# A change to a kernel

A Trainium2 kernel in raw Bass. Each change is traced through the code before it is run; then its result is given, and at the end why.

## The inputs

From the reference program:

~~~python
kernel_name = 'mk_vit_tower_d1_tok_img1024_r4_4b0058'
~~~

The reference program's inputs, by name, type and shape:

~~~text
x: float32 [16, 64, 256, 4]
L0_tok_Wq_w: float32 [64, 64]
L0_tok_Wq_b: float32 [64]
L0_tok_Wk_w: float32 [64, 64]
L0_tok_Wk_b: float32 [64]
L0_tok_Wv_w: float32 [64, 64]
L0_tok_Wv_b: float32 [64]
L0_tok_w_bias: float32 [256, 256]
L0_tok_out_w: float32 [256, 256]
L0_tok_out_b: float32 [256]
L0_tok_ln_g: float32 [256]
L0_tok_ln_b: float32 [256]
L0_tok_local_mask: bool [256, 256]
L0_attn_Wq: float32 [256, 256]
L0_attn_Wk: float32 [256, 256]
L0_attn_Wv: float32 [256, 256]
L0_attn_norm_w: float32 [8, 32]
L0_attn_Wo: float32 [256, 256]
L0_attn_bo: float32 [256]
L0_attn_diff_weight: float32 []
L0_ffn_clip_x: float32 [1]
L0_ffn_clip_down: float32 [1]
L0_ffn_w_gate: float32 [704, 256]
L0_ffn_w_up: float32 [704, 256]
L0_ffn_w_down: float32 [256, 704]
~~~

## The kernel

This version passes the check below. Parts that the changes do not touch are left out, as marked.

~~~python
from contextlib import ExitStack
import concourse.bass as bass
from concourse import mybir
ALU = mybir.AluOpType
ACT = mybir.ActivationFunctionType
AX = mybir.AxisListType
F32 = mybir.dt.float32
BF16 = mybir.dt.bfloat16
U8 = mybir.dt.uint8
I32 = mybir.dt.int32
RMAX = bass.bass_isa.ReduceOp.max
P = 128
NB = 16
L = 256
E = 256
NT = L // P
NK = E // P
NH = 8
DH = E // NH
FH = DH // 2
HG = P // DH
NG = NH // HG
SLOTS = 2 * HG
UNITS = 8
I = 704
NI = (I + P - 1) // P
ROWS = [min(P, I - P * t) for t in range(NI)]
CH = 512
NC = NB * L // CH
TT = CH // P
EPS = 1e-5
EPS_RMS = 1.1920928955078125e-07
QMAX = 127.0
MAGIC = 12582912.0
PAIRS = [[(3, 1, 3), (1, 1, 2), (0, 1, 1)],
         [(0, 2, 3), (1, 2, 2), (5, 1, 1)]]
NPAIR = 6
SROWS = NPAIR * FH
KROWS = SROWS + 2
def slot(g, j):
    return j * NG + g
class Count:
    def __init__(self):
        self.n = 0
        self.k = None
        self.per = 0
    def take(self):
        self.n += 1
        return self.n - 1
    def value(self, n):
        return n if self.k is None else self.k * self.per + n
def at(b, per, off):
    k, c = b
    v = per * c + off
    assert v >= 0, (b, per, off)
    return v if k is None else k * (2 * per) + v
def atp(b, per):
    k, c = b
    v = per * (c // 2 + 1)
    return v if k is None else k * per + v
def back(b, d):
    return (b[0], b[1] - d)
def some(b):
    return b[0] is not None or 0 <= b[1] < NB
def first_of_all(b):
    return b[0] is None and b[1] == 0
def idx(b):
    k, c = b
    return c if k is None else k * 2 + c
FIRST, LAST = 5, 14
TAIL = 4
FILLS = [
    [("max", 2, 11), ("max", 2, 12), ("qkv", 0, 0), ("qkv", 0, 1)],
    [("qkv", 0, 2), ("qkv", 0, 3), ("max", 2, 13), ("max", 2, 14)],
    [("max", 2, 15), ("turn", 2, 1)],
    [],
# ... lines 77 to 81 left out
HEAD = [2, 2, 1, 0, 0, 0, 2, 2]
MIDDLE = [4, 4, 2, 0, 2, 2, 2, 2]
def ring_fills(t, ring):
    return [[(ring.take(), what, back(t, age), j) for what, age, j in fills if some(back(t, age))]
            for fills in FILLS]
def last_of(plan, s, what):
    return [n for n, w, _, _ in plan[s] if w == what][-1]
def schedule(eng, tick, chain=None, links=0):
    ring = Count()
    def peeled(first, end):
        for t in range(first, end):
            tick((None, t), ring_fills((None, t), ring), ring)
    peeled(0, FIRST)
    rounds = (LAST + 1 - FIRST) // 2
    start = ring.n
    for t in range(FIRST, FIRST + 2):
        ring_fills((None, t), ring)
    ring.per = ring.n - start
    ring.n = start
    if chain:
        chain_start, chain.per = chain.n, 2 * links
    with eng.Fori(0, rounds) as k:
        ring.k = k
        if chain:
            chain.k = k
        for t in range(FIRST, FIRST + 2):
            tick((k, t), ring_fills((k, t), ring), ring)
        ring.k = None
        if chain:
            chain.k = None
            assert chain.n == chain_start + chain.per, (chain.n - chain_start, chain.per)
            chain.n = chain_start + rounds * chain.per
    ring.n = start + rounds * ring.per
    peeled(LAST + 1, NB + TAIL)
def build(nc, xt, xn, wa, ba, ob, wbt, maskt, outw, lng, lnb, wq, wk, wv, wo, nw, bo, dwt,
          clipx, clipd, wg, wu, wd, out):
    scr = nc.dram_tensor("split_scratch", [2, 2, P, NPAIR, NG * L], BF16, kind="Internal").ap()
    with ExitStack() as keep:
        def sem(name):
            return keep.enter_context(nc.semaphore(name))
        def kept(name, shape, dt=F32):
            return keep.enter_context(nc.sbuf_tensor(name, shape, dt))
# ... lines 124 to 132 left out
        sdb = kept("sdb", [P, E])
        swd = kept("swd", [P, NK])
        W = {n: sem(n + "_weights_loaded") for n in "mixer bias out_b out_w norm wo qkv".split()}
# ... lines 136 to 138 left out
        S = {n: sem(n) for n in """k_exp q_exp ekv_ready numden_done y_ready yT_done yT_copied out_done
# ... lines 140 to 146 left out
        def stand(eng):
            eng.sem_inc(s_passed, 1)
# ... lines 149 to 151 left out
        with ExitStack() as work:
            def sb(name, shape, dt=F32):
                return work.enter_context(nc.sbuf_tensor(name, shape, dt))
            def ps(name, shape, dt=F32):
                return work.enter_context(nc.psum_tensor(name, shape, dt))
# ... lines 157 to 219 left out
            ex = ps("ex", [P, 2, 512])
# ... lines 221 to 223 left out
            qt = [ex[:, 0].bitcast(BF16), ex[:, 1].bitcast(BF16), osum[:, 0].bitcast(BF16), osum[:, 1].bitcast(BF16)]
            sdp = ex[:, 0]
            s_id = sem("identities_ready")
            s_wq = sem("ffn_weights_quantised")
            s_wt = sem("ffn_weights_turned")
            s_wc = [sem("ffn_turned_copied_even"), sem("ffn_turned_copied_odd")]
            s_inv = sem("ffn_weight_scales_ready")
            s_mg = sem("ffn_weights_rounded")
            s_fv = sem("ffn_weights_vector_chain")
            s_ew = sem("ew_product_ready")
            s_sd = sem("down_scale_diagonal")
            s_sp = sem("down_scale_spread")
            order = (2, 0, 1)
            tiles = [[(t, r) for t, r in enumerate(ROWS)], [(t, r) for t, r in enumerate(ROWS)],
                     [(t, P) for t in range(NK)]]
            turns = []
            for t in range(NI):
                for k in range(NK):
                    turns.append((2, quoted[2][:, k, t * P:t * P + ROWS[t]], P, ROWS[t],
                                  wdt[0:ROWS[t], t, k * P:(k + 1) * P]))
            for n, wt in ((0, wgt), (1, wut)):
                for t in range(NI):
                    for k in range(NK):
                        turns.append((n, quoted[n][0:ROWS[t], t, k * P:(k + 1) * P], ROWS[t], P,
                                      wt[:, k, t * P:t * P + ROWS[t]]))
            with nc.Block() as block:
                @block.sync
                def _(sp):
                    def rows(w):
                        return w.rearrange("(k p) e -> p k e", p=P)
                    def every(v, n):
                        return bass.AP(v.tensor, v.offset, [[0, P], [1, n]])
                    sp.dma_start(xts[:, 0], xt[0].rearrange("(k p) l -> p k l", p=P)).then_inc(s_xt[0], 16)
                    sp.dma_start(was[:], wa).then_inc(W["mixer"], 16)
# ... lines 258 to 277 left out
                    def load_x(b):
                        par = b[1] % 2
                        if some(back(b, 2)):
                            sp.wait_ge(S["k_exp"], at(back(b, 2), 1, 1))
                            sp.wait_ge(S["h0_ready"], at(back(b, 2), 1, 1))
                            stand(sp)
                        sp.dma_start(xts[:, par], xt[bass.ds(idx(b), 1)].rearrange("o (k p) l -> p (o k) l", p=P)
                                     ).then_inc(s_xt[par], 16)
                        sp.dma_start(xns[:, par], xn[bass.ds(idx(b), 1)].rearrange("o (k p) l -> p (o k) l", p=P)
                                     ).then_inc(s_xn[par], 16)
                    def write_parts(b):
                        par = b[1] % 2
                        for side in range(2):
                            for part, ready in enumerate(("qk_high", "qk_middle", "qk_split")):
                                first, step, n = PAIRS[side][part]
                                sp.wait_ge(S[ready], at(b, 2, side + 1))
                                sp.dma_start(scr[par, side, :, first:first + step * (n - 1) + 1:step, :],
                                             spl[:, side, part, :].unsqueeze(1).broadcast_to([P, n, NG * L])
                                             ).then_inc(S["scratch_written"], 16)
                    def load_stacks(b):
                        par = b[1] % 2
                        sp.wait_ge(S["scratch_written"], at(b, 96, 96))
                        stand(sp)
                        if some(back(b, 2)):
                            sp.wait_ge(S["scores_done"], at(back(b, 2), 16, 16))
                        for g in range(NG):
                            for side, dst in ((0, qst), (1, kst)):
                                sp.dma_start(dst[0:SROWS, par, g:NG * SLOTS:NG, :],
                                             scr[par, side, :, :, g * L:(g + 1) * L].rearrange("(j f) n q -> (f n) j q", f=FH)
                                             ).then_inc(s_stack[g][par], 16)
                    def max_row(b, g):
                        par = b[1] % 2
                        for part in range(2):
                            sp.dma_start(qst[SROWS + part:SROWS + part + 1, par, g:NG * SLOTS:NG, :],
                                         mrow[0:SLOTS, g, part, :]).then_inc(s_mrow[g][par], 16)
# ... lines 313 to 327 left out
                def _(pe):
                    def mm(o, a, b, start=True, stop=True):
                        return nc.tensor.matmul(o, a, b, start=start, stop=stop)
                    def turn(o, a):
                        return nc.tensor.transpose(o, a, ident[:])
                    def turn_weights(m):
                        for n in range(m * NI * NK, (m + 1) * NI * NK):
                            _, src, rows, cols, dst = turns[n]
                            if n % (NI * NK) == 0:
                                pe.wait_ge(s_wq, m + 1)
                            if n >= 4:
                                pe.wait_ge(s_wc[n % 2], (n - 4) // 2 + 1)
                            nc.tensor.transpose(qt[n % 4][0:cols, 0:rows], src, identh[0:rows, 0:rows]).then_inc(s_wt, 1)
                    def spread_scales():
                        pe.wait_ge(s_sd, 1)
                        pe.wait_ge(s_wc[0], len(turns) // 2)
                        for k in range(NK):
                            last = nc.tensor.matmul(sdp[:, k * P:(k + 1) * P], onesp, sdt[:, k, :],
                                                    start=True, stop=True)
                        last.then_inc(s_sp, 1)
                    def fill(ring, n, what, b, j):
                        bank = n % 2
                        par = b[1] % 2
                        if what == "turn":
# ... lines 352 to 355 left out
                            last.then_inc(S["ring_filled"], 1)
                            return
                        if n >= 2:
                            pe.wait_ge(S["ring_drained"], ring.value(n - 1))
# ... lines 360 to 368 left out
                        else:
                            h, t = j // 2, j % 2
                            if j == 0:
                                pe.wait_ge(s_xt[par], atp(b, 16))
                                if first_of_all(b):
                                    pe.wait_ge(W["mixer"], 32)
                            last = mm(rg[:, bank, 0:384], xts[:, par, h, t * P:(t + 1) * P], was[:])
                        last.then_inc(S["ring_filled"], 1)
                    def scores(b, u):
                        par = b[1] % 2
                        g, i, kt = u // 4, u // 2 % 2, u % 2
                        if u % 4 == 0:
                            pe.wait_ge(s_mrow[g][par], atp(b, 32))
                        for half in range(2):
                            if b[0] is not None or 16 * b[1] + 2 * u + half - 1 > 0:
                                pe.wait_ge(S["exp_done"], at(b, 16, 2 * u + half - 1))
                            for j in range(2):
                                m = slot(g, (2 * half + j) * 2 + i)
                                last = mm(ex[:, half, j * L:(j + 1) * L],
                                          kst[0:KROWS, par, m, kt * P:(kt + 1) * P],
                                          qst[0:KROWS, par, m, :])
                            last.then_inc(S["scores_done"], 1)
                    def attend(b, u):
                        par = b[1] % 2
                        g, i, kt = u // 4, u // 2 % 2, u % 2
                        pe.wait_ge(S["exp_done"], at(b, 16, 2 * u + 2))
                        if u == 0:
                            pe.wait_ge(S["v_copied"], at(b, 1, 1))
                        if u % 4 == 0 and (b[0] is not None or 2 * b[1] + g > 0):
                            pe.wait_ge(S["combined"], at(b, 2, g))
                        for h in range(HG):
                            c = (g * HG + h) * DH
                            mm(osum[h * DH:(h + 1) * DH, 0, i * L:(i + 1) * L], vs[:, par, kt, c:c + DH],
                               pr[:, u % 2, h, :], kt == 0, kt == 1)
                        for h in range(HG):
                            last = mm(osum[h * DH:(h + 1) * DH, 1, i * L:(i + 1) * L], ones[:],
                                      pr[:, u % 2, h, :], kt == 0, kt == 1)
                        last.then_inc(S["av_done"], 1)
                    def project(bank, acts, weights, s):
                        for t in range(NT):
                            for k in range(NK):
                                last = mm(gen[:, bank, t * E:(t + 1) * E], acts[:, k, t * P:(t + 1) * P],
                                          weights[:, k, :], k == 0, k == NK - 1)
                        last.then_inc(s, 1)
                    def turn_tokens(bank, src, s):
                        for k in range(NK):
                            for t in range(NT):
                                last = turn(gen[:, bank, k * L + t * P:k * L + (t + 1) * P],
                                            src[:, t, k * P:(k + 1) * P])
                        last.then_inc(s, 1)
                    def tick(t, plan, ring):
                        b1, bg, b2, b3, b4 = t, back(t, 1), back(t, 2), back(t, 3), back(t, 4)
                        for s in range(8):
# ... lines 422 to 427 left out
                            if s == 1 and some(bg):
                                pe.wait_ge(S["x1T_copied"], at(bg, 1, 1))
                                if first_of_all(bg):
                                    pe.wait_ge(W["qkv"], 48)
                                for side, w in ((0, wqs), (1, wks)):
# ... lines 433 to 442 left out
                            if s == 2 and some(b1):
                                if some(bg):
                                    pe.wait_ge(S["qk_rest"], at(bg, 2, 2))
                                pe.wait_ge(S["ekv_ready"], at(b1, 1, 1))
                                if first_of_all(b1):
                                    pe.wait_ge(s_ewt, 1)
                                for q in range(NT):
# ... lines 450 to 458 left out
                            if s == 4 and some(b1):
                                pe.wait_ge(S["y_ready"], at(b1, 2, 2))
                                if first_of_all(b1):
                                    pe.wait_ge(s_id, 7)
                                turn_tokens(0, yy, S["yT_done"])
                            if s == 4 and some(b4):
                                pe.wait_ge(S["x2_ready"], at(b4, 1, 1))
                                if not some(b1) and some(bg):
                                    pe.wait_ge(S["qk_rest"], at(bg, 2, 2))
                                turn_tokens(1, x2, S["x2T_done"])
                            if s == 5 and some(b1):
                                pe.wait_ge(S["yT_copied"], at(b1, 1, 1))
                                if first_of_all(b1):
                                    pe.wait_ge(W["out_w"], 16)
                                project(0, yt, ows, S["out_done"])
                                if first_of_all(b1):
                                    for m in range(3):
                                        turn_weights(m)
                                    spread_scales()
                            if s == 5 and some(b3):
                                pe.wait_ge(S["combined"], at(b3, 2, 2))
                                if some(b4):
                                    pe.wait_ge(S["x2T_copied"], at(b4, 1, 1))
                                else:
                                    pe.wait_ge(S["y_ready"], at(b1, 2, 2))
                                for k in range(NK):
                                    for q in range(NT):
                                        last = turn(gen[:, 1, q * E + k * P:q * E + (k + 1) * P],
                                                    ot[:, b3[1] % 2, k, q * P:(q + 1) * P])
                                last.then_inc(S["oT_done"], 1)
                            if not (s == 2 and some(b1)):
                                for f in fl[head:MIDDLE[s]]:
                                    fill(ring, *f)
                            if s == 7 and some(bg):
                                if some(b1):
                                    pe.wait_ge(S["h0_ready"], at(b1, 1, 1))
                                else:
                                    pe.wait_ge(S["qk_rest"], at(bg, 2, 2))
                                project(0, x1t, wvs, S["v_done"])
                            if s == 0:
                                if some(b3):
                                    attend(b3, 7)
                            elif s != 4 and some(b2):
                                attend(b2, s - 1)
                            for f in fl[MIDDLE[s]:]:
                                fill(ring, *f)
                            if s == 0 and some(bg):
                                pe.wait_ge(S["x1_ready"], at(bg, 1, 1))
                                if some(b2):
                                    pe.wait_ge(S["v_copied"], at(b2, 1, 1))
                                turn_tokens(0, x1, S["x1T_done"])
                            if s == 5 and some(b3):
                                pe.wait_ge(S["squared"], at(b3, 2, 2))
                                if first_of_all(b3):
                                    pe.wait_ge(s_wo, 1)
                                project(1, ot[:, b3[1] % 2], wos, S["wo_done"])
                    schedule(pe, tick)
                @block.scalar
                def _(act):
                    def round_weights(m):
                        n = order[m]
                        act.wait_ge(s_id, 7)
                        act.wait_ge(s_inv, m + 1)
                        for t, r in tiles[n]:
                            last = nc.scalar.activation(raw[n][0:r, t, :], raw[n][0:r, t, :], ACT.Identity,
                                                        bias=magicp[0:r, :], scale=winv[0:r, n, t:t + 1])
                        last.then_inc(s_mg, 1)
                    def copies(m):
                        for n in range(m * NI * NK + 1, (m + 1) * NI * NK, 2):
                            _, _, rows, cols, dst = turns[n]
                            act.wait_ge(s_wt, n + 1)
                            nc.scalar.activation(dst, qt[n % 4][0:cols, 0:rows], ACT.Copy).then_inc(s_wc[1], 1)
                    def normalise(which, dst, src, s):
                        for i in range(NT):
                            last = nc.scalar.activation(dst[:, i, :], src[i], ACT.Identity,
                                                        bias=shift[:, which, i:i + 1],
                                                        scale=rst[:, which, i:i + 1])
                        last.then_inc(s, 1)
                    def tick(t, plan, ring):
                        b1, bg, b2, b3, b4 = t, back(t, 1), back(t, 2), back(t, 3), back(t, 4)
                        for s in range(8):
                            if some(b2):
                                for half in range(2):
                                    act.wait_ge(S["scores_done"], at(b2, 16, 2 * s + half + 1))
                                    if half == 0 and (b2[0] is not None or 8 * b2[1] + s - 1 > 0):
                                        act.wait_ge(S["av_done"], at(b2, 8, s - 1))
                                    nc.scalar.activation(pr[:, s % 2, 2 * half:2 * half + 2, :], ex[:, half, :],
# ... lines 546 to 550 left out
                            if s == 1 and some(b1):
                                act.wait_ge(S["ring_drained"], ring.value(last_of(plan, 1, "qkv")) + 1)
                                if first_of_all(b1):
                                    act.wait_ge(s_ew, 1)
                                    nc.scalar.activation(ewt[:], ewt[:], ACT.Exp).then_inc(s_ewt, 1)
# ... lines 556 to 559 left out
                                nc.scalar.activation(eq[:], kvq[:, 2], ACT.Exp, scale=-1.0).then_inc(S["q_exp"], 1)
                                if first_of_all(b1):
                                    round_weights(0)
                                    round_weights(1)
# ... lines 564 to 578 left out
                                    act.wait_ge(S["amax_ready"], at(back(b4, 1), 1, 1))
                                    stand(act)
                                h3 = hall[:, bass.ds(idx(b4), 1)].rearrange("p o t e -> p (o t) e")
                                normalise(2, x2, [h3[:, i, :] for i in range(NT)], S["x2_ready"])
                            if s == 4 and some(b1):
                                act.wait_ge(S["yT_done"], at(b1, 1, 1))
                                if some(bg):
                                    act.wait_ge(S["out_done"], at(bg, 1, 1))
                                nc.scalar.activation(yt[:], gen[:, 0, :], ACT.Copy).then_inc(S["yT_copied"], 1)
                                if first_of_all(b1):
                                    round_weights(2)
                            if s == 4 and some(b4):
                                act.wait_ge(S["x2T_done"], at(b4, 1, 1))
                                nc.scalar.activation(x2t[:, :, bass.ds(idx(b4) * L, L)], gen[:, 1, :], ACT.Copy
                                                     ).then_inc(S["x2T_copied"], 1)
                            if s == 5 and some(b3):
                                act.wait_ge(S["oT_done"], at(b3, 1, 1))
                                if some(back(b3, 1)):
                                    act.wait_ge(S["meansq_read"], at(back(b3, 1), 1, 1))
# ... lines 598 to 601 left out
                            if s == 6 and some(b1):
                                act.wait_ge(S["ln_rstd"], at(b1, 1, 1))
                                normalise(0, hw, [hw[:, i, :] for i in range(NT)], S["xhat_ready"])
                                if first_of_all(b1):
                                    copies(0)
                            if s == 7 and some(bg):
                                act.wait_ge(S["v_done"], at(bg, 1, 1))
                                if some(b3):
                                    act.wait_ge(S["av_done"], at(b3, 8, 8))
                                nc.scalar.activation(vs[:, bg[1] % 2], gen[:, 0, :], ACT.Copy
                                                     ).then_inc(S["v_copied"], 1)
                            if s == 7 and some(b1):
                                act.wait_ge(S["ln2_rstd"], at(b1, 1, 1))
                                if some(bg):
                                    act.wait_ge(S["x1T_done"], at(bg, 1, 1))
                                normalise(1, x1, [h1[:, i, :] for i in range(NT)], S["x1_ready"])
                                if first_of_all(b1):
                                    copies(1)
                                    copies(2)
                    schedule(act, tick)
                @block.vector
                def _(ve):
                    chain = Count()
                    done = [0]
                    def wlink(ins):
                        done[0] += 1
                        ins.then_inc(s_fv, 1)
                        ve.wait_ge(s_fv, done[0])
                    def weight_scales(m):
                        n = order[m]
                        ve.wait_ge(s_wf[n], 16 if n == 2 else 32)
                        for t, r in tiles[n]:
                            last = nc.vector.tensor_reduce(wmax[0:r, n, t:t + 1], raw[n][0:r, t, :], AX.X,
                                                           ALU.max, apply_absolute_value=True)
                        wlink(last)
                        dst = swd[:] if n == 2 else sgu[:, n, :]
                        wlink(nc.vector.tensor_scalar(dst, wmax[:, n, 0:len(tiles[n])], 1.0 / QMAX, None, ALU.mult))
                        nc.vector.reciprocal(winv[:, n, 0:len(tiles[n])], dst).then_inc(s_inv, 1)
                    def clamp_weights(m):
                        n = order[m]
                        ve.wait_ge(s_mg, m + 1)
                        for t, r in tiles[n]:
                            last = nc.vector.tensor_scalar(raw[n][0:r, t, :], raw[n][0:r, t, :],
                                                           MAGIC - QMAX - 1.0, MAGIC + QMAX, ALU.max, ALU.min)
                        wlink(last)
                        for t, r in tiles[n]:
                            last = nc.vector.tensor_scalar(quoted[n][0:r, t, :], raw[n][0:r, t, :],
                                                           MAGIC, None, ALU.subtract)
                        last.then_inc(s_wq, 1)
                    def copy(n):
                        _, _, rows, cols, dst = turns[n]
                        ve.wait_ge(s_wt, n + 1)
                        nc.vector.tensor_copy(dst, qt[n % 4][0:cols, 0:rows]).then_inc(s_wc[0], 1)
                    def copies(m):
                        for n in range(m * NI * NK, (m + 1) * NI * NK, 2):
                            copy(n)
                    def scale_wo():
                        ve.wait_ge(W["wo"], 64)
                        nc.vector.tensor_scalar(dwb[:, 1:2], dwb[:, 0:1], -1.0, None, ALU.mult)
                        wlink(nc.vector.tensor_scalar(dwb[:, 2:3], dwb[:, 0:1], -1.0, 1.0, ALU.mult, ALU.add))
                        for k in range(NK):
                            nc.vector.tensor_scalar(wos[:, k, :], wos[:, k, :], nws[:, k:k + 1], dwb[:, 2:3],
                                                    ALU.mult, ALU.mult)
                        nc.vector.tensor_scalar(bob[:], bob[:], dwb[:, 2:3], None, ALU.mult).then_inc(s_wo, 1)
                    def spread_scales():
                        ve.wait_ge(s_id, 4)
                        for k in range(NK):
                            last = nc.vector.tensor_scalar(sdt[:, k, :], ident[:], swd[:, k:k + 1], None, ALU.mult)
                        last.then_inc(s_sd, 1)
                    def link(ins):
                        n = chain.take()
                        ins.then_inc(S["vector_chain"], 1)
                        ve.wait_ge(S["vector_chain"], chain.value(n) + 1)
                    def stats(which, src, s):
                        for i in range(NT):
                            last = nc.vector.bn_stats(bst[:, which, i, :], src[i])
                        link(last)
                        stand(ve)
                        for i in range(NT):
                            last = nc.vector.bn_aggr(mv[:, which, i, :], bst[:, which, i, :])
                        link(last)
                        nc.vector.tensor_scalar(shift[:, which, :], mv[:, which, :, 0], -1.0, None, ALU.mult)
                        nc.vector.tensor_scalar(var[:, which, :], mv[:, which, :, 1], EPS, None,
                                                ALU.add).then_inc(s, 1)
                    def drain(ring, n, what, b, j):
                        bank = n % 2
                        par = b[1] % 2
                        ve.wait_ge(S["ring_filled"], ring.value(n) + 1)
                        if what == "turn":
                            if some(back(b, 1)):
                                ve.wait_ge(s_mrow[j][(b[1] + 1) % 2], atp(back(b, 1), 32))
                            link(nc.vector.tensor_copy(mrow[0:SLOTS, j, 0, :], rg[0:SLOTS, bank, 0:L]))
                            last = nc.vector.tensor_tensor(mrow[0:SLOTS, j, 1, :], rg[0:SLOTS, bank, 0:L],
                                                           mrow[0:SLOTS, j, 0, :], ALU.subtract)
                        elif what == "max":
                            g, t, pair = j // 8, j // 4 % 2, j % 4
                            c = g * SLOTS + pair * 2
                            last = nc.vector.tensor_reduce(nm[:, par, t, c:c + 2],
                                                           rg[:, bank, :].rearrange("p (s k) -> p s k", s=2),
                                                           AX.X, ALU.max, negate=True)
                        else:
                            h, t = j // 2, j % 2
                            if j == 0 and some(back(b, 1)):
                                ve.wait_ge(S["ekv_ready"], at(back(b, 1), 1, 1))
                                ve.wait_ge(S["q_exp"], at(back(b, 1), 1, 1))
                            last = nc.vector.tensor_tensor(
                                kvq[:, :, t, h * P:(h + 1) * P], rg[:, bank, 0:384].rearrange("p (w c) -> p w c", w=3),
                                bas[:].rearrange("p (w c) -> p w c", w=3), ALU.add)
                        last.then_inc(S["ring_drained"], 1)
                    def combine(b, g):
                        ve.wait_ge(S["av_done"], at(b, 8, 4 * g + 4))
                        link(nc.vector.transpose(st[:], osum[:, 1, :]))
                        link(nc.vector.reciprocal(sr[:], st[:].rearrange("p (n c) -> p n c", c=DH)[:, :, 0]))
                        link(nc.vector.transpose(rr[:], sr[:].unsqueeze(2).broadcast_to([P, 16, DH])))
                        link(nc.vector.tensor_tensor(tt[:], osum[:, 0, :], rr[:], ALU.mult))
                        if some(back(b, 2)):
                            ve.wait_ge(S["wo_done"], at(back(b, 2), 1, 1))
                        nc.vector.scalar_tensor_tensor(ot[:, b[1] % 2, g, :], tt[:, L:2 * L], dwb[:, 1:2], tt[:, 0:L],
                                                       ALU.mult, ALU.add).then_inc(S["combined"], 1)
                    def tick(t, plan, ring):
# ... lines 722 to 724 left out
                        for s in range(8):
# ... lines 726 to 732 left out
                                    ve.wait_ge(S["qk_high"], at(bg, 2, side + 1))
                                    if side == 0 and some(b2):
                                        ve.wait_ge(S["qk_split"], at(b2, 2, 2))
                                    nc.vector.tensor_tensor(rest[:, side, :], gen[:, side, :], spl[:, side, 0, :],
                                                            ALU.subtract).then_inc(S["qk_rest"], 1)
                            if s == 3 and some(b1):
                                if first_of_all(b1):
                                    weight_scales(0)
                                    weight_scales(1)
                                ve.wait_ge(S["q_exp"], at(b1, 1, 1))
                                for q in range(NT):
                                    ve.wait_ge(S["numden_done"], at(b1, 2, q + 1))
                                    link(nc.vector.scalar_tensor_tensor(yw[:, q, :], eq[:, q, :], 1.0,
                                                                        gen[:, q, E:2 * E], ALU.add, ALU.mult))
                                    link(nc.vector.reciprocal(yw[:, q, :], yw[:, q, :]))
                                    if q == 0 and some(bg):
                                        ve.wait_ge(S["yT_done"], at(bg, 1, 1))
                                    nc.vector.tensor_tensor(yy[:, q, :], gen[:, q, 0:E], yw[:, q, :], ALU.mult
                                                            ).then_inc(S["y_ready"], 1)
                            if s == 4 and first_of_all(b1):
                                clamp_weights(0)
                                weight_scales(2)
                                clamp_weights(1)
                                scale_wo()
                            if s == 4 and some(b2):
                                combine(b2, 0)
                            if s == 7 and some(b1):
                                ve.wait_ge(S["h1_ready"], at(b1, 1, 1))
                                stats(1, [h1[:, i, :] for i in range(NT)], S["ln2_stats"])
                                if first_of_all(b1):
                                    copies(1)
                                    copies(2)
                                    ve.wait_ge(s_sp, 1)
                                    nc.vector.tensor_copy(sdb[:], sdp[:, 0:E])
                            for f in plan[s][head:]:
                                drain(ring, *f)
                            if s == 0 and some(b4):
                                ve.wait_ge(S["wo_done"], at(b4, 1, 1))
                                ve.wait_ge(S["rms_ready"], at(b4, 1, 1))
                                ve.wait_ge(S["h1_kept"], at(b4, 1, 1))
                                for i in range(NT):
                                    last = nc.vector.scalar_tensor_tensor(
                                        h3[:, i, :], gen[:, 1, i * E:(i + 1) * E], rms[:, i:i + 1], h3[:, i, :],
# ... lines 776 to 786 left out
                            if s == 5 and some(b1):
                                ve.wait_ge(S["out_done"], at(b1, 1, 1))
                                ve.wait_ge(S["xnb_ready"], at(b1, 1, 1))
                                nc.vector.tensor_tensor(hw[:], gen[:, 0, :].rearrange("p (t e) -> p t e", t=NT),
                                                        xns[:, b1[1] % 2], ALU.add).then_inc(S["h0_ready"], 1)
                                ve.wait_ge(S["h0_ready"], at(b1, 1, 1))
                                stats(0, [hw[:, i, :] for i in range(NT)], S["ln_stats"])
                                if first_of_all(b1):
                                    spread_scales()
                                    clamp_weights(2)
                                    copies(0)
                    nc.vector.memset(ones[:], 1.0)
                    nc.vector.memset(expo[:], -0.5)
                    wlink(nc.vector.memset(wmax, 1.0))
                    ve.wait_ge(W["bias"], 32)
                    nc.vector.tensor_tensor(ewt[:], ewt[:], msk[:].bitcast(U8), ALU.mult).then_inc(s_ew, 1)
                    schedule(ve, tick, chain, 2 * NT + 3 * 2 + NG * 4 + NG)
                @block.gpsimd
                def _(pool):
                    nc.gpsimd.memset(ident[:], 0.0).then_inc(s_id, 1)
# ... lines 807 to 818 left out
                    def power(dst, src, s):
                        nc.gpsimd.tensor_tensor(dst, src, expo[:], ALU.pow).then_inc(s, 1)
                    def every(v):
                        return v.unsqueeze(1).broadcast_to([P, NT, E])
                    def scales(which, b, powered, s):
                        power(rst[:, which, :], var[:, which, :], powered)
                        pool.wait_ge(powered, at(b, 1, 1))
                        nc.gpsimd.tensor_tensor(shift[:, which, :], shift[:, which, :], rst[:, which, :], ALU.mult
                                                ).then_inc(s, 1)
                    def tick(t, plan, ring):
                        b1, bg, b3, b4 = t, back(t, 1), back(t, 3), back(t, 4)
                        if some(b1):
                            par = b1[1] % 2
                            pool.wait_ge(s_xn[par], atp(b1, 16))
                            if first_of_all(b1):
                                pool.wait_ge(W["out_b"], 16)
                            nc.gpsimd.tensor_tensor(xns[:, par], xns[:, par], every(obb[:]), ALU.add
# ... lines 836 to 876 left out
        with ExitStack() as ffn:
            def sb(name, shape, dt=F32):
                return ffn.enter_context(nc.sbuf_tensor(name, shape, dt))
# ... lines 880 to 895 left out
            gup = ffn.enter_context(nc.psum_tensor("gup", [P, 3, 2, 512], F32))
            F = {n: sem("ffn_" + n) for n in """clip_loaded clip_exp constants inverse_ready top_ready top_spread scale_ready
                x_magic xq_clamped xq_ready gate_done up_done silu_done
                ups_ready even_ready odd_ready hid_max chain""".split()}
            def ntile(c, t):
                return c * NI + t
            def of(c, t):
                if t < 0:
                    c, t = c - 1, t + NI
                return c * (NI // 2) + t // 2 + 1
            def made(eng, c, t):
                eng.wait_ge(F["odd_ready" if t % 2 else "even_ready"], of(c, t))
            def chunks(eng, chunk):
                chunk(0, True, False)
                with eng.Fori(1, NC - 1) as c:
                    chunk(c, False, False)
                chunk(NC - 1, False, True)
            with nc.Block() as block:
                @block.sync
                def _(sp):
                    for j, c in enumerate((clipx, clipd)):
                        sp.dma_start(clip[:, j:j + 1], bass.AP(c.tensor, c.offset, [[0, P], [1, 1]])
                                     ).then_inc(F["clip_loaded"], 16)
# ... lines 919 to 924 left out
                    def spread(j):
                        pool.wait_ge(F["top_ready"], j + 1)
                        nc.gpsimd.partition_all_reduce(top[:, j, 1:2], top[:, j, 0:1], P, RMAX
                                                       ).then_inc(F["top_spread"], 1)
                    def chunk(c, first, last):
                        for t in range(1, NI, 2):
                            r = ROWS[t]
                            pool.wait_ge(F["ups_ready"], of(c, t))
                            nc.gpsimd.tensor_tensor(hid[0:r, t, bass.ds(c * CH, CH)], ups[0:r, t // 2, :],
                                                    sil[0:r, t % 3, :], ALU.mult).then_inc(F["odd_ready"], 1)
# ... lines 935 to 944 left out
                    def magic_of(c):
                        v = x2t[:, :, bass.ds(c * CH, CH)]
                        nc.scalar.activation(v, v, ACT.Identity, bias=magic[:], scale=inv[:, 0:1]
                                             ).then_inc(F["x_magic"], 1)
# ... lines 949 to 968 left out
                def _(ve):
                    done = [0]
                    def link(ins):
                        done[0] += 1
                        ins.then_inc(F["chain"], 1)
                        ve.wait_ge(F["chain"], done[0])
                    def scale_of(j):
                        ve.wait_ge(F["top_spread"], j + 1)
                        link(nc.vector.tensor_scalar(scl[:, j:j + 1], top[:, j, 1:2], sig[:, j:j + 1],
                                                     1.0 / QMAX, ALU.mult, ALU.mult))
                        nc.vector.reciprocal(inv[:, j:j + 1], scl[:, j:j + 1]).then_inc(F["inverse_ready"], 1)
# ... lines 980 to 984 left out
                    scale_of(0)
                    nc.vector.tensor_scalar(sga[:], sgu[:], scl[:, 0:1], None, ALU.mult).then_inc(F["scale_ready"], 1)
                    def quantise(c):
                        v = x2t[:, :, bass.ds(c * CH, CH)]
                        ve.wait_ge(F["x_magic"], c + 1)
                        nc.vector.tensor_scalar(v, v, MAGIC - QMAX - 1.0, MAGIC + QMAX, ALU.max, ALU.min
                                                ).then_inc(F["xq_clamped"], 1)
                        ve.wait_ge(F["xq_clamped"], c + 1)
                        nc.vector.tensor_scalar(xq[:, :, bass.ds(c * CH, CH)], v, MAGIC, None, ALU.subtract
                                                ).then_inc(F["xq_ready"], 1)
                    def largest(c, half):
                        t = half * NI // 2
                        made(ve, c, t + NI // 2 - 2)
                        made(ve, c, t + NI // 2 - 1)
                        nc.vector.tensor_reduce(hmx[:, half, bass.ds(c, 1)],
                                                hid[:, t:t + NI // 2, bass.ds(c * CH, CH)], AX.XY, ALU.max,
                                                apply_absolute_value=True).then_inc(F["hid_max"], 1)
                    def chunk(c, first, last):
                        for t in range(0, NI, 2):
                            r = ROWS[t]
                            ve.wait_ge(F["up_done"], ntile(c, t) + 1)
                            ve.wait_ge(F["silu_done"], ntile(c, t) + 1)
                            nc.vector.scalar_tensor_tensor(hid[0:r, t, bass.ds(c * CH, CH)], gup[0:r, t % 3, 1, :],
                                                           sga[0:r, 1, t:t + 1], sil[0:r, t % 3, :],
                                                           ALU.mult, ALU.mult).then_inc(F["even_ready"], 1)
                            if t == 0 and not last:
                                quantise(c + 1)
                            if t > 0 and not first:
                                largest(c - 1, t // 2 - 1)
# ... lines 1014 to 1021 left out
                    scale_of(1)
                    nc.vector.tensor_scalar(sda[:], sdb[:], scl[:, 1:2], None, ALU.mult).then_inc(F["scale_ready"], 1)
                @block.tensor
                def _(pe):
# ... lines 1026 to 1044 left out
            D = {n: sem("down_" + n) for n in """magic first_clamp hq_ready done scaled out_ready""".split()}
# ... lines 1046 to 1048 left out
            dn = ffn.enter_context(nc.psum_tensor("dn", [P, 2, 512], F32))
            dnb = [dn, gup[:, 0]]
            def pairs(eng, chunk):
                for j in range(2):
                    chunk(j, j, True)
                with eng.Fori(1, NC // 2) as k:
                    for j in range(2):
                        chunk(k * 2 + j, j, False)
            with nc.Block() as block:
                @block.scalar
                def _(act):
                    act.wait_ge(F["inverse_ready"], 2)
                    def chunk(c):
                        v = hid[:, :, bass.ds(c * CH, CH)]
                        nc.scalar.activation(v, v, ACT.Identity, bias=magic[:], scale=inv[:, 1:2]
                                             ).then_inc(D["magic"], 1)
                    with act.Fori(0, NC) as c:
                        chunk(c)
                @block.vector
                def _(ve):
                    def quantise(c, par, first):
                        ve.wait_ge(D["magic"], c + 1)
                        if not first:
                            ve.wait_ge(D["done"], c - 1)
                        nc.vector.tensor_scalar(hq[:, par], hid[:, :, bass.ds(c * CH, CH)], MAGIC - QMAX - 1.0, MAGIC,
                                                ALU.max, ALU.subtract).then_inc(D["first_clamp"], 1)
                        ve.wait_ge(D["first_clamp"], c + 1)
                        nc.vector.tensor_scalar(hq[:, par], hq[:, par], QMAX, None, ALU.min).then_inc(D["hq_ready"], 1)
                    def scale(c, par, before):
                        ve.wait_ge(D["done"], c + 1)
                        if before is not None:
                            ve.wait_ge(s_outp[par], before * 16)
                        nc.vector.tensor_tensor(ob[:, par], dnb[par].rearrange("p n (t e) -> p (n t) e", e=E),
                                                sda[:].unsqueeze(1).broadcast_to([P, TT, E]), ALU.mult
                                                ).then_inc(D["scaled"], 1)
# ... lines 1084 to 1098 left out
                    def chunk(c, par, first):
                        pe.wait_ge(D["hq_ready"], c + 1)
                        if not first:
                            pe.wait_ge(D["scaled"], c - 1)
                        for q in range(TT):
                            for t in range(NI):
                                r = ROWS[t]
                                last = nc.tensor.matmul(dnb[par][:, q // 2, (q % 2) * E:(q % 2 + 1) * E],
                                                        hq[0:r, par, t, q * P:(q + 1) * P], wdt[0:r, t, :],
                                                        start=t == 0, stop=t == NI - 1)
                        last.then_inc(D["done"], 1)
                    pairs(pe, chunk)
                @block.gpsimd
                def _(pool):
                    def chunk(c, par, first):
                        pool.wait_ge(D["scaled"], c + 1)
                        nc.gpsimd.tensor_tensor(ob[:, par], ob[:, par], hrows[:, bass.ds(c * TT, TT), :], ALU.add
                                                ).then_inc(D["out_ready"], 1)
                    pairs(pool, chunk)
                @block.sync
                def _(sp):
                    def chunk(c, par, first):
                        sp.wait_ge(D["out_ready"], c + 1)
                        stand(sp)
                        sp.dma_start(orows[:, bass.ds(c * TT, TT), :], ob[:, par]).then_inc(s_outp[par], 16)
                    pairs(sp, chunk)
                    for par in range(2):
                        sp.wait_ge(s_outp[par], NC // 2 * 16)
def kernel(**inputs):
# ... lines 1128 to 1134 left out
    F_ = x.shape[1]
# ... lines 1136 to 1154 left out
    args = [nc.dram_tensor(n, v.shape, mybir.dt.from_np(v.dtype), kind="ExternalInput").ap()
            for n, v in arrays.items()]
    args.append(nc.dram_tensor("out_h", (NB * L, E), F32, kind="ExternalOutput").ap())
# ... lines 1158 to 1161 left out
~~~

## The check

Each version is built for the chip and then run in the instruction-level simulator with its race detector on. The run must end, and the outputs must be finite and agree with the reference within bounds. A version can fail by a data race, a semaphore race, a deadlock, NaN or inf, wrong values, a read of memory that it has not written, or a refusal by the build. The simulator fills memory that was never written with NaN and refuses most reads of bytes that still belong to an earlier tile.

## Change 1, to the kernel above

~~~diff
--- before.py
+++ after.py
@@ -64,6 +64,8 @@
     return b[0] is not None or 0 <= b[1] < NB
 def first_of_all(b):
     return b[0] is None and b[1] == 0
+def second(b):
+    return b[0] is None and b[1] == 1
 def idx(b):
     k, c = b
     return c if k is None else k * 2 + c
@@ -472,9 +474,8 @@
                                     pe.wait_ge(W["out_w"], 16)
                                 project(0, yt, ows, S["out_done"])
                                 if first_of_all(b1):
-                                    for m in range(3):
-                                        turn_weights(m)
-                                    spread_scales()
+                                    turn_weights(0)
+                                    turn_weights(1)
                             if s == 5 and some(b3):
                                 pe.wait_ge(S["combined"], at(b3, 2, 2))
                                 if some(b4):
@@ -495,6 +496,9 @@
                                 else:
                                     pe.wait_ge(S["qk_rest"], at(bg, 2, 2))
                                 project(0, x1t, wvs, S["v_done"])
+                                if second(b1):
+                                    turn_weights(2)
+                                    spread_scales()
                             if s == 0:
                                 if some(b3):
                                     attend(b3, 7)
@@ -585,7 +589,7 @@
                                 if some(bg):
                                     act.wait_ge(S["out_done"], at(bg, 1, 1))
                                 nc.scalar.activation(yt[:], gen[:, 0, :], ACT.Copy).then_inc(S["yT_copied"], 1)
-                                if first_of_all(b1):
+                                if second(b1):
                                     round_weights(2)
                             if s == 4 and some(b4):
                                 act.wait_ge(S["x2T_done"], at(b4, 1, 1))
@@ -617,6 +621,7 @@
                                 normalise(1, x1, [h1[:, i, :] for i in range(NT)], S["x1_ready"])
                                 if first_of_all(b1):
                                     copies(1)
+                                if second(b1):
                                     copies(2)
                     schedule(act, tick)
                 @block.vector
@@ -739,6 +744,8 @@
                                 if first_of_all(b1):
                                     weight_scales(0)
                                     weight_scales(1)
+                                if second(b1):
+                                    weight_scales(2)
                                 ve.wait_ge(S["q_exp"], at(b1, 1, 1))
                                 for q in range(NT):
                                     ve.wait_ge(S["numden_done"], at(b1, 2, q + 1))
@@ -751,8 +758,6 @@
                                                             ).then_inc(S["y_ready"], 1)
                             if s == 4 and first_of_all(b1):
                                 clamp_weights(0)
-                                weight_scales(2)
-                                clamp_weights(1)
                                 scale_wo()
                             if s == 4 and some(b2):
                                 combine(b2, 0)
@@ -761,6 +766,7 @@
                                 stats(1, [h1[:, i, :] for i in range(NT)], S["ln2_stats"])
                                 if first_of_all(b1):
                                     copies(1)
+                                if second(b1):
                                     copies(2)
                                     ve.wait_ge(s_sp, 1)
                                     nc.vector.tensor_copy(sdb[:], sdp[:, 0:E])
@@ -793,8 +799,10 @@
                                 stats(0, [hw[:, i, :] for i in range(NT)], S["ln_stats"])
                                 if first_of_all(b1):
                                     spread_scales()
+                                    clamp_weights(1)
+                                    copies(0)
+                                if second(b1):
                                     clamp_weights(2)
-                                    copies(0)
                     nc.vector.memset(ones[:], 1.0)
                     nc.vector.memset(expo[:], -0.5)
                     wlink(nc.vector.memset(wmax, 1.0))
~~~

### Trace

1. The hunks in order.
- Helper `second(b)`: true for `(None, 1)`, which is tick 1 when applied to b1.
- PE s==5, tick 0: keeps `turn_weights(0)` and `turn_weights(1)`, drops `turn_weights(2)` and `spread_scales()`. Touches `qt` (`ex` and `osum` banks), `s_wt`, `s_wc`, `s_sp`.
- PE s==7: `turn_weights(2)` and `spread_scales()` follow `project(0, x1t, wvs, ...)` in tick 1.
- ACT s==4: `round_weights(2)` moves to tick 1. Touches `raw[1]`, `s_mg`.
- ACT s==7: `copies(2)` moves to tick 1. Touches `qt[1]`, `qt[3]`, `s_wc[1]`.
- VE s==3: `weight_scales(2)` moves here, tick 1. Touches `wmax`, `sgu`, `winv`, `s_inv`.
- VE s==4: loses `weight_scales(2)` and `clamp_weights(1)`.
- VE s==7: `copies(2)`, the `s_sp` wait and the `sdb` copy move to tick 1.
- VE s==5: `clamp_weights(1)` and `copies(0)` in tick 0, `clamp_weights(2)` in tick 1.

2. Sizes and numbering. I = 704, so NI = 6; NK = 2; each m has 12 turns and `turns` has 36. m=0 is n 0..11, m=1 is 12..23, m=2 is 24..35. `order = (2, 0, 1)`, so m=0 is the down weight, m=1 gate, m=2 up. FIRST = 5, so ticks 0 and 1 are both peeled and `(None, 1)` does occur, exactly once.

3. Does VE `spread_scales()`, still in tick 0, now read `swd` before it is written? `swd` is the destination when n == 2, which is m = 0. `weight_scales(0)` stays at s==3 of tick 0 and orders that write by `wlink`. Closed: `wmax[:, 1]`, `sgu[:, 1]` and `winv[:, 1]` come later, and `spread_scales()` reads none of them.

4. Do the weight semaphores keep their sequence? `s_inv` rises to 1 and 2 in tick 0 and 3 in tick 1; ACT waits 1, 2, 3 in `round_weights`. `s_mg` rises 1, 2, 3; VE waits 1 at s4, 2 at s5 and 3 at s5 of tick 1. `s_wq` rises 1, 2, 3; PE waits the same values. `wlink` numbers itself in issue order on the one VE queue, so moving the calls keeps `done[0]` consistent.

5. Can tick 0 deadlock? PE at s5 needs `s_wq` 1 (VE s4), then at n=4 needs `s_wc[0]` 1 from VE `copies(0)`. VE reaches that after `clamp_weights(1)`, which needs only `s_mg` 2 from ACT, already issued earlier in tick 0. `out_done` is issued by PE before the turns. `copies(1)` on VE and ACT at s7 frees the remaining turns, with `h1_ready` and `ln2_rstd` coming through the normalisation chain. No cycle in the printed lines.

6. Can tick 1 deadlock? PE at s7 issues `v_done` first, then waits `s_wq` 3. VE s5 of tick 1 supplies it after `s_mg` 3 from ACT s4. n=24 needs `s_wc[0]` ≥ 11, met by n=20. n=28 needs `s_wc[0]` ≥ 13, met when VE copies n=24 at s7 after `h1_ready`. ACT at s7 waits `v_done` and `x1T_done` of block 0, both issued earlier on PE. `spread_scales` waits `s_wc[0]` ≥ 18, and VE waits `s_sp` only after its 18 even copies. No cycle here either.

7. Who else uses the `qt` banks near tick 1? `qt[0]` and `qt[1]` are `ex[:, 0]` and `ex[:, 1]`; `qt[2]` and `qt[3]` are the `osum` banks. `scores`, `attend` and `combine` act on b2 or b3, absent in tick 1, so the turns themselves meet no attention traffic. In tick 2, b2 is block 0 and `scores(b2, 0)` becomes the first writer of `ex` outside the one-time weight work.

8. Is the last ACT read of `ex[:, 1]` ordered before that writer? ACT `copies(2)` does odd n 25..35. n=33 has n % 4 = 1 and reads `qt[1] = ex[:, 1]`; its increment takes `s_wc[1]` to 17. PE waits on `s_wc[1]` only through `pe.wait_ge(s_wc[n % 2], (n - 4) // 2 + 1)`, whose largest odd case is n=35: (31)//2+1 = 16, which is copy n=31. `spread_scales` waits `s_wc[0]`, the even counter. Nothing printed waits for 17 or 18 on `s_wc[1]`.

9. Could another wait carry the order? For block 0, u=0, half=1 the guard `16 * b[1] + 2 * u + half - 1 > 0` gives 0, so PE takes no `exp_done` wait before writing `ex[:, 1]`. `s_mrow[0]` is the remaining printed wait; it follows VE and a DMA. It could carry ACT's progress only if ACT signalled something after copy 33. After `copies(2)` closes ACT's s==7, ACT's next step is s=0 of tick 2, whose first line is `act.wait_ge(S["scores_done"], at(b2, 16, 2 * s + half + 1))`, a wait for scores half 0. Its earlier signals, `v_copied` and `x1_ready`, are issued before the copies. So ACT's only signals before that wait are on `s_wc[1]`, and no one reads them at that height. The first `exp_done` comes after the copies, but half 1 does not wait for it.

10. Did the earlier placement have this gap? There `copies(2)` ended tick 0, and ACT then produced tick 1 signals such as `yT_copied`, which PE waits on at s==5 of tick 1 before reaching tick 2. ACT is a strict FIFO queue, so those later completions covered copy 33. The move removes precisely that tick. The result is an ACT read of `ex[:, 1]` and a PE matmul write into the same bank and quadrants with nothing between. The Trainium skill's PSUM page asks for a semaphore guard by bank × quadrant and describes such overlap as a collision error.

11. The neighbours. n=35 reads `osum[:, 1]`; `attend(b2, 0)` waits `exp_done` 2, produced by ACT after that copy, so this one is covered. The VE read of `sdp = ex[:, 0]` into `sdb` against scores half 0 depends on where the ring fills and the first `turn` fall; FILLS and the head of PE's tick are partly left out, so it stays open. The storage behind `raw` and `quoted` is also left out, so a tick 1 overlap with it is not decided.

12. Weighing. Counters and liveness hold. The missing edge from ACT copy n=33 to PE's half 1 scores of block 0 exists on every schedule, since ACT sends nothing else in between; only an unseen wait in the omitted lines could close it. The forecast is a data race on the `ex` bank, met early in tick 2 before any output is compared.

Verdict before the run: it fails with a data race (chance of passing: 9 in 100).

### Result

The version failed with a data race.

~~~text
PsumBankConflict: PSUM bank conflict (core 0): PE WRITE(ex) and the earlier Activation READ(ex) both use PSUM bank 1, partitions 0-31, and nothing orders them: the earlier instruction is Activation instruction #52 and engine PE is only synchronized with Activation instructions through #51.
Prior Instruction I-2668 : ACT Activation wait:S[ffn_weights_turned]>=34 out=[dt.bfloat16@wut_set+1216:[[1408, 128], [1, 128]]] in=[dt.bfloat16@ex_set+1024:[[2048, 128], [1, 128]], 0, 1, 0] func=ActivationFunctionType.Copy  update:S[ffn_turned_copied_odd]++1
Current Instruction I-549 :  PE Matmult out=[dt.float32@ex_set+512:[[1024, 128], [1, 256]]] in=[dt.bfloat16@qst_set+2048:[[8192, 98], [1, 256]], dt.bfloat16@kst_set+2048:[[8192, 98], [1, 128]]] start_tensor_calc=True stop_tensor_calc=True tile_size=(128, 128) tile_position=(0, 0) 
~~~

## Trying a fix

Step 8 found it: PE I-549 is the first half 1 matmul, and Activation I-2668 (wait 34) is copy n=33; no PE wait reaches its `s_wc[1]` count. Step 11 left open the `sdb` copy of bank `ex[:, 0]`, which signals nothing; it gets a count as well.

~~~diff
--- before.py
+++ after.py
@@ -382,4 +382,7 @@
                         if u % 4 == 0:
                             pe.wait_ge(s_mrow[g][par], atp(b, 32))
+                        if u == 0 and first_of_all(b):
+                            pe.wait_ge(s_wc[0], len(turns) // 2 + 1)
+                            pe.wait_ge(s_wc[1], len(turns) // 2)
                         for half in range(2):
                             if b[0] is not None or 16 * b[1] + 2 * u + half - 1 > 0:
@@ -770,5 +773,5 @@
                                     copies(2)
                                     ve.wait_ge(s_sp, 1)
-                                    nc.vector.tensor_copy(sdb[:], sdp[:, 0:E])
+                                    nc.vector.tensor_copy(sdb[:], sdp[:, 0:E]).then_inc(s_wc[0], 1)
                             for f in plan[s][head:]:
                                 drain(ring, *f)
~~~

PE now waits for 18 odd copies and for 18 even copies plus the `sdb` read, so both `ex` banks are free before the first scores. The nineteenth even count follows `s_sp`, hence follows PE's wait for 18, so it should disturb no earlier wait. VE and ACT reach these counts in tick 1 without any scores, so no deadlock is expected. Left-out storage of `raw` and `quoted` overlapping a tick 2 write is the main remaining risk. Chance of passing: 80 in 100.

The patched version passed the check.

The run confirms the two hunks together, in the simulator's check only, as the patched version was not run on a chip; it does not show that the `sdb` signal was needed. The patch cures the fault with real waits and keeps the move. It gives up overlap: scores half 0 also waits for the odd copies, and 17 would cover n=33. The odd wait could also stand in PE's `spread_scales()`, beside `pe.wait_ge(s_wc[0], len(turns) // 2)`, by the printed lines; that placement was not run.

## Why change 1 failed

The deciding rule is in the Trainium skill's PSUM page: accesses by two engines to one bank and quadrant need a semaphore between them. Before the change, `yT_copied` of tick 1 followed `copies(2)` in ACT's queue, and PE awaited it ahead of the first scores. A chip could be harmed too: the page reports a collision error and wrong data when such accesses overlap. Whether they overlap in time here was not run.

The trace in hindsight. The forecast was right. Step 8 decided it with the largest odd wait, step 9 showed that no exp wait or later ACT signal reaches PE in time, and step 10 named the protection lost with the move. Steps 5 and 6, on liveness, rested on printed lines; the patched version ran to the end, which bears them out with the new waits in place. Step 11 left the VE read of `sdp` open. The failing run does not settle it, since a VE read still to come would not have been reported there, and the patched version orders that read, so its pass does not show whether the order was missing. The doubt about `raw` and `quoted` storage brought no report in the patched version, which was simulated in full.

To carry over. When one-time work in borrowed PSUM banks moves to a later tick, recount the next owner's first-trip guards and find which awaited signal follows each engine's last borrowed read; a wait lagging by four turns does not by itself cover the last copies.
